# A change to a kernel

A Trainium2 kernel in raw Bass. Each change is traced through the code before it is run; then its result is given, and at the end why.

## The inputs

From the reference program:

~~~python
kernel_name = 'mk_gnn_preln_d4_gnn_r8_62d817'
~~~

The reference program's inputs, by name, type and shape:

~~~text
x: float32 [6250, 128]
src: int32 [106250]
dst: int32 [106250]
edge_type_4: int32 [106250]
edge_weight: float32 [106250]
L0_gnn_weight: float32 [128, 128]
L0_gnn_bias: float32 [128, 1]
L1_gnn_W: float32 [128, 128]
L1_gnn_att_src: float32 [4, 32]
L1_gnn_att_dst: float32 [4, 32]
L1_gnn_bias: float32 [128]
L2_gnn_WAl: float32 [4, 128, 128]
L2_gnn_WAr: float32 [4, 128, 128]
L2_gnn_bA: float32 [4, 128]
L2_gnn_WBl: float32 [4, 128, 128]
L2_gnn_WBr: float32 [4, 128, 128]
L2_gnn_bB: float32 [4, 128]
L2_gnn_Wlin: float32 [1024, 128]
L2_gnn_blin: float32 [128]
L3_gnn_W1: float32 [128, 128]
L3_gnn_b1: float32 [128]
L3_gnn_gamma1: float32 [128]
L3_gnn_beta1: float32 [128]
L3_gnn_W2: float32 [128, 128]
L3_gnn_b2: float32 [128]
L3_gnn_gamma2: float32 [128]
L3_gnn_beta2: float32 [128]
~~~

## The kernel

This version passes the check below. Parts that the changes do not touch are left out, as marked.

~~~python
import numpy as np
import concourse.bass as bass
from concourse import mybir
from contextlib import ExitStack
F32 = mybir.dt.float32
I32 = mybir.dt.int32
I16 = mybir.dt.int16
BF16 = mybir.dt.bfloat16
ALU = mybir.AluOpType
ACT = mybir.ActivationFunctionType
AX = mybir.AxisListType
P = 128
# ... lines 13 to 19 left out
def hold(eng, sem, value):
    eng.wait_ge(sem, value)
    if not isinstance(value, int):
        eng.nop(nofuse=True)
def program(nc, x, src, dst, etype, weight, w0, b0, w1, att_src, att_dst, b1,
            wal, war, ba, wbl, wbr, bb, wlin, blin,
            g1w, g1b, g1gamma, g1beta, g2w, g2b, g2gamma, g2beta, out):
    N, D = x.shape
    E = src.shape[0]
    NT4 = wal.shape[0]
    HEADS, DH = att_src.shape
    NB = -(-N // P)
    LASTN = N - (NB - 1) * P
    GB = 7
    NG = NB // GB
    assert NG * GB == NB
    CT = 4
    RING = 4
    RP, RK = 104, 8
    NT = RP * RK
    NCH = NT // CT
    NIT = NCH // RING
    assert NT * P >= E and NCH % RING == 0
    CE = CT * P
    FULLT = E // P
    TAILE = E - FULLT * P
    LASTK = FULLT - (RK - 1) * RP
    XW = D + HEADS
    MIN_NORM = 1e-15
    MAXNORM = float(np.float32(1.0) - np.float32(0.004))
    CLIP = float(np.float32(1.0 - 1e-7))
    EPS = 1e-5
    BIG = 1e30
    FAR = 2.0 ** 50
    LIF_T = 25
    SLOTS = 4
    REGS = 4
# ... lines 57 to 65 stand in the diff
    def dram(name, shape, dt=F32):
        return nc.dram_tensor(name, shape, dt, kind="Internal").ap()
    row_tabs = [dram(f"row_tab{k}", (NB * P, D)) for k in range(3)]
    gat_tab = dram("gat_tab", (NB * P, XW))
    typed_tab = dram("typed_tab", (NB * P * NT4, D))
    typed_b_tab = dram("typed_b_tab", (NB * P * NT4, D))
    list_dram = dram("list_dram", (NT * P, 2))
    gat_rows = dram("gat_rows", (NCH, P, CT * XW))
    dst_rows = dram("dst_rows", (NT * P,), I16)
    range_dram = [dram(f"range_dram{k}", (NCH, 2)) for k in range(2)]
    ctx = ExitStack()
    with ctx:
# ... lines 78 to 81 left out
        X = sb("X", [P, NB * D])
        H = sb("H", [P, NBP * D])
        T = sb("T", [P, NT * 2 * HEADS])
        ACC = sb("ACC", [P, NB * XW])
        EX = sb("EX", [P, NT * HEADS])
        IOTA = sb("IOTA", [P, NBP * P], I16)
# ... lines 88 to 90 left out
        SRCF = sb("SRCF", [P, NT])
        KEYF = sb("KEYF", [P, NT])
        DSTF = sb("DSTF", [P, NT])
        WF = sb("WF", [P, NT])
        PB = sb("PB", [P, NBP])
        IDENT = sb("IDENT", [P, P])
        LOWER = sb("LOWER", [P, P])
        RANGES = sb("RANGES", [1, REGS * NCH], I32)
        RANGES_SRC = sb("RANGES_SRC", [1, REGS * NCH], I32)
        REC = sb("REC", [P, 2 * NT])
        REC3 = REC[:, :].rearrange("p (t w) -> p t w", w=2)
        LIST_KEY, LIST_SRC = REC3[:, :, 0], REC3[:, :, 1]
        PLACE = sb("PLACE", [P, NT], I32)
        KCOL = sb("KCOL", [P, BUCKETS])
        CHUNK_AT = sb("CHUNK_AT", [P, 1])
        ONE = sb("ONE", [P, 1])
# ... lines 107 to 111 left out
        DINV = sb("DINV", [P, NB])
        IDX = sb("IDX", [P, RING * CT], I32)
        G = sb("GATHERED", [P, RING * CT * XW])
        G3 = G[:, :].rearrange("p (t f) -> p t f", f=XW)
# ... lines 116 to 121 left out
        ROWI = sb("ROWI", [P, RING * CE], I16)
        HT = ROWI[:, 0:2 * GB * P].bitcast(F32)
        SMALL = sb("SMALL", [P, 64])
# ... lines 125 to 128 left out
        WL2 = sb("WL2", [P, (2 * NT4 + 1) * D])
        VEC = sb("VEC", [P, 9 * D])
        YROW, B1R, BXR, GB1, GG1, GE1, GB2, GG2, GE2 = (VEC[:, k * D:(k + 1) * D] for k in range(9))
        ATT = EQ[:, D:3 * D]
        ACB = ACC[:, :].bitcast(BF16)
        PS = ctx.enter_context(nc.psum_tensor("PS", [P, 8 * 512], F32))
        def bank(k, n=1):
            return PS[:, 512 * k:512 * (k + n)]
        RI = T[0:RP, 0:3 * RK * P].bitcast(I32)
# ... lines 138 to 145 stand in the diff
        NB_STAGE, NB_HT = (ACC[:, 2048 + k * D:2048 + (k + 1) * D] for k in range(2))
        NB_TYPED = ACC[:, 0:NT4 * D]
        DR = ACC[0:RP, 0:2 * CE].bitcast(I32)
        WN = ACC[:, 2 * CE:2 * CE + 4 * NT4 * D]
        WT = ACC[:, 2 * CE + 4 * NT4 * D:2 * CE + 8 * NT4 * D]
        BROW = SCR[0:2 * NT4, 0:D]
        BCOL = SMALL[:, 0:2 * NT4]
        WLIN = T[:, 3 * RSZ:3 * RSZ + 2 * NT4 * D]
        W0N = EQ[:, 3 * D:4 * D]
        RANGEF = T[0:1, 4 * RSZ:4 * RSZ + 4 * NCH]
# ... lines 156 to 170 left out
        s_stored = sem("s_stored")
        s_out = sem("s_out")
        class Walk:
            def __init__(self, n, gathers=True, adds=True, rounds=0, gathered=None, like=None):
                self.free = sem(f"free_{n}")
# ... lines 176 to 179 left out
                self.gathered = gathered or [sem(f"gathered_{n}_{u}") for u in range(RING if gathers or adds else 0)]
# ... lines 181 to 195 left out
        kept = [sem(f"kept_{u}") for u in range(RING)]
        s_node = sem("s_node")
        a_src_kept = sem("a_src_kept")
# ... lines 199 to 210 left out
        counted, totals_ready, offsets_ready = sem("counted"), sem("totals_ready"), sem("offsets_ready")
        ranked, placed = sem("ranked"), sem("placed")
        s_pair_src, s_range_src = sem("s_pair_src"), sem("s_range_src")
        listed = [sem(f"listed_{k}") for k in range(2)]
        list_in = sem("list_in")
        nb_staged, nb_turned, nb_ht, nb_mm = (sem(f"nb_{n}") for n in ("staged", "turned", "ht", "mm"))
# ... lines 217 to 222 left out
        class Dense:
            def __init__(self, n, product=True):
                self.stage = sem(f"dense_stage_{n}")
                self.tr = sem(f"dense_tr_{n}")
                if product:
                    self.ht = sem(f"dense_ht_{n}")
                    self.mm = sem(f"dense_mm_{n}")
# ... lines 230 to 272 left out
        STAGE = G[:, 0:GB * D]
# ... lines 274 to 285 left out
        RUN = RK * P
# ... lines 287 to 290 left out
        MAXL = [H[0:RP, h * RUN:(h + 1) * RUN] for h in range(HEADS)]
        ENDS = SMALL[0:RP, 0:4 * HEADS]
# ... lines 293 to 296 left out
        def z_chunk(c):
            return Z[:, bass.ds(c * CT * HEADS, CT * HEADS)].rearrange("p (t h) -> p t h", h=HEADS)
# ... lines 299 to 306 left out
        SPK = [ACB[:, k * GB * D:(k + 1) * GB * D] for k in (10, 11)]
        IDB = WSB[:, :]
        SPIKES = PS[:, 0:1024].rearrange("p (a f) -> p a f", a=2)[:, :, 0:GB * D // 2]
# ... lines 310 to 337 left out
        def _(sp):
            def bcast(dst_, src_):
                n = src_.shape[0]
                sp.dma_start(dst_, src_.rearrange("(o n) -> o n", o=1).to_broadcast([P, n])).then_inc(s_in, 16)
# ... lines 342 to 379 left out
            with nc.allow_non_contiguous_dma(reason="two words per chunk"):
                sp.dma_start(range_dram[0].rearrange("(j p) t -> p j t", p=RP),
                             SMALL[0:RP, 24:28].rearrange("p (j t) -> p j t", t=2)).then_inc(s_drow, 16)
                sp.wait_ge(s_drow, 32)
                for k in range(2):
                    sp.dma_start(RANGEF[0:1, k * NCH:(k + 1) * NCH],
                                 range_dram[0][:, k:k + 1].rearrange("c o -> o c")).then_inc(s_drow, 16)
            sp.wait_ge(s_tab, 1)
            sp.dma_start(row_tabs[0].rearrange("(b p) f -> p b f", p=P), T3).then_inc(s_stored, 16)
            def store_groups(name, table, rows):
                for g in range(NG):
                    sp.wait_ge(n_out, norms[name] * NG + g + 1)
                    sp.dma_start(table[g * GB * P:(g + 1) * GB * P, :].rearrange("(b p) f -> p b f", p=P),
                                 group(rows, g)).then_inc(s_stored, 16)
            store_groups("l1", gat_tab, A3)
            sp.wait_ge(s_stored, 16 * (NG + 1))
            sp.dma_start(DST16, dst_rows.rearrange("(p e) -> p e", p=RP)).then_inc(dst_run_in, 16)
            def edge_row(c, u):
                hold(sp, walks["ga"].free, c + 1)
                sp.dma_start(ROWI[:, u * CE:(u + 1) * CE],
                             dst_rows[bass.ds(c * CE, CE)].rearrange("(o e) -> o e", o=1)
                             .to_broadcast([P, CE])).then_inc(row_in[u], 16)
            wk = walks["g1"]
            def keep_rows(i, last_):
                for u in range(RING):
# ... lines 405 to 407 left out
                    hold(sp, wk.gathered[u], 16 * CT * (i + 1))
                    sp.dma_start(gat_rows[bass.ds(c, 1)].rearrange("o p f -> p (o f)"),
                                 G[:, u * CT * XW:(u + 1) * CT * XW]).then_inc(kept[u], 16)
            for u in range(3):
                edge_row(u, u)
            with sp.Fori(0, NIT - 1) as i:
                keep_rows(i, False)
# ... lines 415 to 429 stand in the diff
                    hold(sp, v_made, c + 1)
                    sp.dma_start(G[:, u * CT * XW:(u + 1) * CT * XW],
                                 gat_rows[bass.ds(c, 1)].rearrange("o p f -> p (o f)")).then_inc(walks["gb"].gathered[u], 16)
            tv = typed_tab.rearrange("(n t) f -> n (t f)", t=NT4)
            with sp.Fori(0, NG) as g:
                for t in range(GB):
                    hold(sp, typed_made[t % 2], g * len(range(t % 2, GB, 2)) + (t // 2 + 2))
                    sp.dma_start(tv[bass.ds((g * GB + t) * P, P), :],
                                 typed_stage(t % SLOTS)).then_inc(typed_stored[t % SLOTS], 16)
            for k in range(2):
                sp.wait_ge(listed[k], 16 * (NT // 2))
            sp.dma_start(REC[:, :], list_dram.rearrange("(p r) w -> p (r w)", p=P)).then_inc(list_in, 16)
            tb = typed_b_tab.rearrange("(n t) f -> n (t f)", t=NT4)
            with sp.Fori(0, NB) as i:
                hold(sp, nb_made, i + 2)
                sp.dma_start(tb[bass.ds(i * P, P), :], NB_TYPED).then_inc(nb_stored, 16)
# ... lines 446 to 455 left out
        def _(pool):
            pool.memset(ONE[:, :], 1.0).then_inc(s_const, 1)
            pool.memset(IDENT[:, :], 0.0).then_inc(s_const, 1)
            pool.memset(LOWER[:, :], 1.0).then_inc(s_const, 1)
# ... lines 460 to 468 left out
            pool.iota(KCOL[:, :], pattern=[[1, BUCKETS]], base=0, channel_multiplier=0,
                      allow_small_or_imprecise_dtypes=True).then_inc(s_const, 1)
            pool.iota(CHUNK_AT[:, :], pattern=[[1, 1]], base=0, channel_multiplier=CE,
                      allow_small_or_imprecise_dtypes=True).then_inc(s_const, 1)
            def gather(wk, c, u, table, width, tiles=range(CT)):
                hold(pool, wk.free, c + 1)
                hold(pool, wk.idx, c + (wk.turn * NCH + 1))
                for t in tiles:
                    k = u * CT + t
                    rows = G3[:, k, 0:width]
                    pool.indirect_dma_start(out=rows, out_offset=None, in_=table,
                                            in_offset=bass.IndirectOffsetOnAxis(ap=IDX[:, k:k + 1], axis=0),
                                            ).then_inc(wk.gathered[u], 16)
            def walk(name, table, width):
                with pool.Fori(0, NIT) as i:
                    for u in range(RING):
# ... lines 485 to 492 stand in the diff
                    if t % BATCH == 0 and turn:
                        pool.wait_ge(listed[k], turn * (16 * BATCH))
                    pool.indirect_dma_start(out=list_dram,
# ... lines 496 to 502 stand in the diff
            pool.wait_ge(nb_stored, 16 * (NB + 1))
            walk("l2b", typed_b_tab, D)
            pool.wait_ge(s_stored, 16 * (2 * NG + 1))
            walk("l3a", row_tabs[1], D)
            pool.wait_ge(s_stored, 16 * (3 * NG + 1))
            walk("l3b", row_tabs[2], D)
        @block.tensor
        def _(pe):
            mm = nc.tensor.matmul
            pe.wait_ge(s_const, 9)
            pe.wait_ge(s_rows, 1)
            for a in range(4):
                for k in range(RK):
                    last = nc.tensor.transpose(bank(2 * a + k // 4)[:, (k % 4) * RP:(k % 4 + 1) * RP],
                                               RF[:, a * RSZ + k * P:a * RSZ + (k + 1) * P], IDENT[0:RP, 0:RP])
            last.then_inc(s_cols, 1)
# ... lines 519 to 522 left out
            nc.tensor.transpose(PS[:, 2560:2560 + 2 * NT4], BROW, IDENT[0:2 * NT4, 0:2 * NT4]).then_inc(s_wt, 1)
# ... lines 524 to 532 left out
            for k in range(2 * NT4):
                t, side = k % NT4, k // NT4
                last = mm(PS[:, 2560:2560 + D], BCOL[:, k:k + 1].to_broadcast([P, P]),
                          WLIN[:, (2 * t + side) * D:(2 * t + side + 1) * D], start=(k == 0), stop=(k == 2 * NT4 - 1))
            last.then_inc(s_wt, 1)
            pe.wait_ge(s_info, 1)
            def dense(name, count, w):
                k, F = denses[name], w.shape[1]
                pe.wait_ge(s_h, count)
                with pe.Fori(0, NG) as g:
                    hold(pe, dn.stage, g + (k * NG + 1))
                    for t in range(GB):
                        last = nc.tensor.transpose(PS[:, t * P:(t + 1) * P],
                                                   STAGE[:, t * D:(t + 1) * D], IDENT[:, :])
                    last.then_inc(dn.tr, 1)
                    hold(pe, dn.ht, g + (k * NG + 1))
                    hold(pe, dn.out, g + (k * (NG + 1) + 1))
                    for t in range(GB):
                        at = (2 + t // 3) * 512 + (t % 3) * F
                        last = mm(PS[:, at:at + F], HT[:, t * P:(t + 1) * P], w, start=True, stop=True)
                    last.then_inc(dn.mm, 1)
            def dense_groups(name, w):
                k, F = norms[name], w.shape[1]
                for g in range(NG):
                    pe.wait_ge(n_normed, k * NG + g + 1)
                    pe.wait_ge(dn.ht, (k + 1) * NG + g)
                    for t in range(GB):
                        last = nc.tensor.transpose(PS[:, t * P:(t + 1) * P],
                                                   H3[:, g * GB + t, :], IDENT[:, :])
                    last.then_inc(dn.tr, 1)
# ... lines 563 to 565 left out
                    for t in range(GB):
                        last = mm(product(g, t, F), HT[:, t * P:(t + 1) * P], w, start=True, stop=True)
                    last.then_inc(dn.mm, 1)
            read, blocks, block_values, others = ranges(pe, RING)
            def sums(rows, ready, k, p):
                pe.wait_ge(ready, k + 1)
                for t in range(CT):
                    r = rows(t)
                    last = mm(bank(p)[:, 0:r.shape[1]], onehot(p, t), r, start=(t == 0), stop=(t == CT - 1))
                return last
            def aggregate(name, rows_ready, rows, table=RANGES, parts=((NIT, None, None),), sets=1):
                wk = walks[name]
                def chunk(i, u, beside):
                    c = RING * i + u
                    rows_ready(i, u)
                    if sets == 1:
                        read(c, 0, table)
                    more, before, first = block_values(u % sets)
                    hold(pe, wk.added, c + 1)
                    sums(lambda t: rows(u, t), wk.onehot, c + wk.turn * NCH, u % 2).then_inc(wk.sums, 1)
                    with others(u % sets):
                        with pe.Fori(0, more) as w:
                            sums(lambda t: rows(u, t), wk.more_onehot, before + w, u % 2).then_inc(wk.more_sums, 1)
                        hold(pe, wk.more_added, before + more + 1)
                    if beside:
                        beside(i, u)
                start = 0
                for n, beside, after in parts:
                    with pe.Fori(0, n) as j:
                        for u in range(RING):
                            chunk(j + start, u, beside)
                    if after:
                        after()
                    start += n
            def gathered(name):
                return lambda i, u: hold(pe, walks[name].gathered[u], 16 * CT * (i + (walks[name].rounds * NIT + 1)))
            def gathered_row(u, t):
                return G3[:, u * CT + t, 0:D]
# ... lines 604 to 614 stand in the diff
                for t in range(CT):
                    last = mm(bank(k)[:, t * AW:(t + 1) * AW], onehots_[:, t * P:(t + 1) * P],
                              AMP[:, bass.ds(b * AW, AW)], start=True, stop=True)
                return last
            def spread_chunk(c, u):
                p = u % 2
                read(c, 0)
                more, before, first = block_values(0)
                hold(pe, scored, c + 1)
                hold(pe, ot_ready, c + 2)
                spread_block(2 + p, EQB[:, p * CE:(p + 1) * CE], first).then_inc(adm_ready, 1)
                with others(0):
                    with pe.Fori(0, more) as w:
# ... lines 628 to 640 stand in the diff
                    last = nc.tensor.transpose(PS[0:RP, h * RUN + k * P:h * RUN + (k + 1) * P],
                                               z_runs(h)[:, k, :], IDENT[:, :])
                last.then_inc(z_turned, 1)
            pe.wait_ge(ends_made, 1)
            for k in range(4):
                last = nc.tensor.transpose(PS[0:HEADS, k * RP:(k + 1) * RP], ENDS[:, k * HEADS:(k + 1) * HEADS],
                                           IDENT[0:RP, 0:RP])
            last.then_inc(ends_turned, 1)
            pe.wait_ge(carry_made, 1)
            for k in range(2):
                last = nc.tensor.transpose(PS[0:RP, 512 + k * HEADS:512 + (k + 1) * HEADS],
                                           CARRY_ROW[:, k * RP:(k + 1) * RP], IDENT[0:HEADS, 0:HEADS])
            last.then_inc(carry_turned, 1)
            for h in range(HEADS):
                pe.wait_ge(max_made, h + 1)
                for k in range(RK):
                    last = nc.tensor.transpose(runs_bank(h)[:, k // 4, k % 4, :], MAXL[h][:, k * P:(k + 1) * P],
                                               IDENT[0:RP, 0:RP])
                last.then_inc(max_turned, 1)
            aggregate("gb", lambda i, u: hold(pe, v_made, RING * i + (u + 1 + RING)),
                      lambda u, t: VX[:, u * CT + t, :])
            with pe.Fori(0, NG) as g:
                hold(pe, counts_out, g + 1)
                for t in range(LIF_T):
                    hold(pe, spk_ready, g * LIF_T + (t + 3))
                    for k in range(2):
                        last = mm(SPIKES[:, k, :], IDB, SPK[t % 2][:, k * (GB * D // 2):(k + 1) * (GB * D // 2)],
                                  start=(t == 0), stop=(t == LIF_T - 1))
                    last.then_inc(spk_counted, 1)
            pe.wait_ge(s_h, 2)
            with pe.Fori(0, NG) as g:
                hold(pe, dn2.stage, g + 1)
                hold(pe, c_out, g + 1)
                for t in range(GB):
                    last = nc.tensor.transpose(PS[:, t * P:(t + 1) * P], STAGE[:, t * D:(t + 1) * D], IDENT[:, :])
                last.then_inc(dn2.tr, 1)
# ... lines 677 to 682 left out
                for t in range(GB):
                    if t == 6:
                        hold(pe, typed_made[0], g * len(range(0, GB, 2)) + 2)
                    mm(bank(2 + t % 6), HT[:, t * P:(t + 1) * P], WL2[:, 0:NT4 * D],
                       start=True, stop=True).then_inc(dn2.mm, 1)
            def typed_b(i, u):
                if u == 0:
                    hold(pe, nb_staged, i + 1)
                    hold(pe, nb_ht, i + 1)
                    nc.tensor.transpose(bank(2)[:, 0:P], NB_STAGE, IDENT[:, :]).then_inc(nb_turned, 1)
                if u == 2:
                    hold(pe, nb_ht, i + 2)
                    hold(pe, nb_made, i + 1)
                    mm(bank(3), NB_HT, WL2[:, (NT4 + 1) * D:(2 * NT4 + 1) * D], start=True, stop=True).then_inc(nb_mm, 1)
# ... lines 697 to 703 left out
        def _(act):
# ... lines 705 to 709 left out
            def dense(dn, before, count):
                def stage(g):
                    cols_ = slice(0, GB * D) if isinstance(g, int) else bass.ds(g * GB * D, GB * D)
                    nc.scalar.activation(STAGE, H[:, cols_], ACT.Copy).then_inc(dn.stage, 1)
# ... lines 714 to 716 left out
                act.wait_ge(s_h, count)
# ... lines 718 to 722 left out
            def norm_groups(name, out_rows=None, scaled=False, relu=False):
                k = norms[name]
                def scale_rows(g):
                    if g < NG:
                        for b in range(g * GB, (g + 1) * GB):
                            last = nc.scalar.activation(H3[:, b, :], T3[:, b, :], ACT.Copy, scale=DINV[:, b:b + 1])
                        last.then_inc(n_biased, 1)
# ... lines 730 to 732 left out
                for step in range(NG + 3):
# ... lines 734 to 744 left out
                    if out_rows and 0 <= g < NG:
                        act.wait_ge(dn.tr, (k + 1) * NG + g + 1)
                        act.wait_ge(dn.mm, (k + 1) * NG + g)
                        nc.scalar.activation(HT[:, :], PS[:, 0:GB * D], ACT.Relu if relu else ACT.Copy).then_inc(dn.ht, 1)
                    g = step - 3
                    if out_rows and 0 <= g < NG:
                        act.wait_ge(dn.mm, (k + 1) * NG + g + 1)
                        out_rows(g).then_inc(n_out, 1)
            def attention_rows(g):
                F = D + 2 * HEADS
                for c0, c1, dest in ((0, XW, A3), (XW, F, AM[:, :].rearrange("p (b k) -> p b k", k=HEADS))):
# ... lines 756 to 759 left out
                    last = nc.scalar.activation(dest[:, g * GB + 6, :], product(g, 6, F, c0, c1), ACT.Copy)
                return last
            def scaled_rows(g):
                for t in range(GB):
                    last = nc.scalar.activation(T3[:, g * GB + t, :], product(g, t, D), ACT.Copy,
                                                scale=DINV[:, g * GB + t:g * GB + t + 1])
                return last
            def first_indices(wk, column):
                act.wait_ge(wk.free, RING)
                nc.scalar.activation(IDX[:, :], column[:, 0:RING * CT], ACT.Copy).then_inc(wk.idx, RING)
            def next_indices(wk, column, i, u):
                nc.scalar.activation(IDX[:, u * CT:(u + 1) * CT],
                                     column[:, bass.ds((RING * (i + 1) + u) * CT, CT)], ACT.Copy).then_inc(wk.idx, 1)
# ... lines 773 to 810 left out
            def onehot_rows(c, u, rows):
# ... lines 812 to 817 left out
                nc.scalar.activation(SCRB[:, CE:2 * CE], ROWI[:, u * CE:(u + 1) * CE], ACT.Abs,
                                     bias=NODE[:, bass.ds(first, 1)], scale=float(FAR)).then_inc(far_made, 1)
                hold(act, far_made, c + 1)
                hold(act, adm_ready, c + 1)
                nc.scalar.activation(EQB[:, p * CE:(p + 1) * CE], SCRB[:, CE:2 * CE], ACT.Relu,
                                     bias=ONE[:, :], scale=-1.0).then_inc(ot_ready, 1)
                with others(0):
                    hold(act, ot_ready, c + 2)
                    with act.Fori(0, more) as w:
                        hold(act, more_ot_ready, before + w + 1)
                        nc.scalar.activation(SCRB[:, CE:2 * CE], ROWI[:, u * CE:(u + 1) * CE], ACT.Abs,
                                             bias=NODE[:, bass.ds(within(first + w + 1, NB), 1)],
                                             scale=float(FAR)).then_inc(more_far_made, 1)
                        hold(act, more_far_made, before + w + 1)
                        hold(act, more_adm_ready, before + w + 1)
                        nc.scalar.activation(SCRB[:, 0:CE], SCRB[:, CE:2 * CE], ACT.Relu,
                                             bias=ONE[:, :], scale=-1.0).then_inc(more_ot_ready, 1)
                hold(act, ot_ready, c + 2)
                hold(act, more_ot_ready, before + more + 1)
                act.nop(nofuse=True).then_inc(walks["ga"].free, 1)
            def beside_scores(i, last_):
                for u in range(RING):
                    c = RING * i + u
                    if not (last_ and u >= 1):
                        onehot_rows(c + 3, (u + 3) % RING, 16 * (i + (1 if u == 0 else 2)))
                    if not last_:
                        hold(act, wk.gathered[u], 16 * CT * (i + 1))
                        next_indices(wk, SRCF, i, u)
# ... lines 846 to 851 left out
            with act.Fori(0, NIT) as i:
                for u in range(RING):
                    c = RING * i + u
                    hold(act, walks["gb"].free, c + 1)
                    nc.scalar.activation(VX[:, u * CT:(u + 1) * CT, D:XW], z_chunk(c), ACT.Exp).then_inc(ex_kept, 1)
# ... lines 857 to 860 left out
            with act.Fori(0, NG) as g:
                for t in range(LIF_T):
# ... lines 863 to 865 left out
                    nc.scalar.activation(OVER[t % 2], MEM[t % 2], ACT.Relu, bias=SMALL[:, 49:50]).then_inc(over_ready, 1)
# ... lines 867 to 871 left out
            def typed_even(g, last_):
                hold(act, dn2.tr, g + 1)
                nc.scalar.activation(HT[:, :], PS[:, 0:GB * D], ACT.Copy).then_inc(dn2.ht, 1)
                if not last_:
                    nc.scalar.activation(STAGE, H[:, bass.ds((g + 1) * GB * D, GB * D)], ACT.Copy).then_inc(dn2.stage, 1)
# ... lines 877 to 907 left out
        def _(dve):
# ... lines 909 to 915 left out
            def tt(o, a, b, op):
                step(v.tensor_tensor(o, a, b, op))
            def ts(o, a, s1, s2=None, op0=ALU.mult, op1=None):
                step(v.tensor_scalar(o, a, s1, s2, op0, op1) if op1 is not None
                     else v.tensor_scalar(o, a, s1, None, op0))
            def stt(o, a, s, b, op0, op1):
                step(v.scalar_tensor_tensor(out=o, in0=a, scalar=s, in1=b, op0=op0, op1=op1))
            def total(o, a, op=ALU.add):
                step(v.tensor_reduce(o, a, axis=AX.X, op=op))
# ... lines 925 to 943 left out
            two = SMALL[0:RP, 24:28].rearrange("p (j t) -> p t j", t=2)
# ... lines 945 to 974 left out
            def chunk_table(rows, table):
                first, count_, one, cum = (rows[:, m * NCH:(m + 1) * NCH] for m in range(4))
                PI = table[:, :].rearrange("p (c k) -> p k c", k=REGS)
                step(v.memset(one, 1.0))
                step(v.memset(table[:, :], 0))
                step(v.tensor_copy(PI[:, 0, :], count_))
                step(v.tensor_tensor_scan(cum, one, count_, 0.0, ALU.mult, ALU.add))
                tt(cum, cum, count_, ALU.subtract)
                step(v.tensor_copy(PI[:, 1, :], cum))
                step(v.tensor_copy(PI[:, 2, :], first))
# ... lines 985 to 1057 left out
            def copy_dense(name, F, places):
                k_ = denses[name]
                dve.sem_inc(dn.out, 1)
                with dve.Fori(0, NG) as g:
                    hold(dve, dn.mm, g + (k_ * NG + 1))
                    at = 2 * 512
                    for c0, c1, dest in places(g):
# ... lines 1065 to 1067 left out
                        last = v.tensor_copy(dest[:, 6, :], PS[:, at + 1024 + c0:at + 1024 + c1])
                    last.then_inc(dn.out, 1)
                dve.wait_ge(dn.out, (k_ + 1) * (NG + 1))
            def onehots(c, b, p, weights=None, column=DSTF):
# ... lines 1072 to 1077 left out
                for t in range(CT):
                    last = v.tensor_scalar(onehot(p, t), IOTA[:, bass.ds(b * P, P)], DSTF[:, bass.ds(c * CT + t, 1)],
                                           weights[:, bass.ds(c * CT + t, 1)], ALU.is_equal, ALU.mult)
                return last
            def all_added(wk, banks, table):
                dve.wait_ge(wk.added, NCH + banks)
                more, before, first = blocks(NCH - 1, table)
                hold(dve, wk.more_added, before + more + 1)
            def aggregate(name, result, F, weights=None, ahead=None, column=DSTF, table=RANGES,
                          parts=((NIT - 1, None, None),), sets=2):
                wk = walks[name]
                def add(b, p):
                    dest = result(b)
                    return v.tensor_tensor(dest, dest, bank(p)[:, 0:F], ALU.add)
                def chunks(i, last_, beside=None):
                    for u in range(RING):
                        c = RING * i + u
                        p = u % 2
                        if ahead:
                            ahead(i, c, u, last_)
                        if not (last_ and u == RING - 1):
                            if sets == 2:
                                read(c + 1, 1 - p, table)
                            onehots(c + 1, block_values((u + 1) % sets)[2], 1 - p, weights, column).then_inc(wk.onehot, 1)
                        more, before, first = block_values(u % sets)
                        hold(dve, wk.sums, c + (wk.turn * NCH + 1))
                        hold(dve, wk.added, c + 2)
                        add(first, p).then_inc(wk.added, 1)
                        with others(u % sets):
                            with dve.Fori(0, more) as w:
                                b = within(first + w + 1, NB)
                                onehots(c, b, p, weights, column).then_inc(wk.more_onehot, 1)
                                hold(dve, wk.more_sums, before + w + 1)
                                add(b, p).then_inc(wk.more_added, 1)
                        dve.nop(nofuse=True).then_inc(wk.free, 1)
                        if beside:
                            beside(i, u)
                dve.sem_inc(wk.added, 2)
                dve.sem_inc(wk.more_added, 1)
                if sets == 2:
                    read(0, 0, table)
                onehots(0, block_values(0)[2], 0, weights, column).then_inc(wk.onehot, 1)
                start = 0
                for n, beside, after in parts:
                    with dve.Fori(0, n) as j:
                        chunks(j + start, False, beside and (lambda i, u, j=j, beside=beside: beside(j, u)))
                    if after:
                        after()
                    start += n
                chunks(NIT - 1, True)
                all_added(wk, 2, table)
# ... lines 1129 to 1194 left out
            total(small(5), H3)
# ... lines 1196 to 1199 left out
            ts(small(9), small(18), CLIP, None, ALU.min)
            artanh(small(16), small(9))
            step(v.reciprocal(small(9), small(18)))
            tt(small(16), small(16), small(9), ALU.mult)
            tt(small(16), small(16), small(17), ALU.mult)
            tt(T3, T3, spread(small(16)), ALU.mult)
# ... lines 1206 to 1212 stand in the diff
            ask()
            ts(small(7), small(4), MIN_NORM, None, ALU.max)
            ask()
            step(v.reciprocal(small(9), small(7)))
            tt(small(17), small(6), small(9), ALU.mult)
            tt(small(18), small(17), small(4), ALU.mult)
# ... lines 1219 to 1224 left out
            stt(T3, A3[:, :, 0:D], 0.0, spread(small(16)), ALU.max, ALU.mult)
            ask()
            total(small(5), H3)
# ... lines 1228 to 1240 left out
            dve.sem_inc(walks["g1"].free, RING)
# ... lines 1242 to 1249 left out
            dve.sem_inc(walks["ga"].free, RING)
# ... lines 1251 to 1266 left out
            def at_edges(o, k):
                return v.tensor_reduce(o, bank(k)[:, 0:n * NP3].rearrange("p (t i k) -> p t k i", t=CT, i=NP3),
                                       axis=AX.X, op=ALU.add)
            def a_dst(c, u):
                read(c, u % 2)
                more, before, first = block_values(u % 2)
                AT3 = A_DST[:, bass.ds(c * n, n)].rearrange("p (t h) -> p t h", h=HEADS)
                hold(dve, adm_ready, c + 3)
                at_edges(AT3, 2 + u % 2).then_inc(scored, 1)
                with others(u % 2):
                    hold(dve, scored, c + 3)
                    with dve.Fori(0, more) as w:
                        hold(dve, more_adm_ready, before + w + 2)
                        hold(dve, more_scored, 2 * (before + w) + 2)
# ... lines 1281 to 1367 stand in the diff
            tt(Z, Z, A_DST, ALU.add)
            stt(Z, Z, 0.2, Z, ALU.mult, ALU.max)
            dve.sem_inc(z_made, 1)
            for h in range(HEADS):
                dve.wait_ge(z_turned, h + 1)
                step(v.tensor_tensor_scan(MAXL[h], RESET[:, 0:RUN], PS[0:RP, h * RUN:(h + 1) * RUN], -BIG,
# ... lines 1374 to 1405 left out
            for h in range(HEADS):
                dve.wait_ge(max_turned, h + 1)
                for b in range(2):
                    tt(z_runs(h)[:, 4 * b:4 * b + 4, :], z_runs(h)[:, 4 * b:4 * b + 4, :], runs_bank(h)[:, b, :, :], ALU.subtract)
# ... lines 1410 to 1412 left out
            def weigh(c, u, rows):
                hold(dve, wk.gathered[u], rows)
                hold(dve, ex_kept, c + 1)
                v.tensor_tensor(VX[:, u * CT:(u + 1) * CT, 0:D].rearrange("p t (h d) -> p t h d", h=HEADS),
                                G3[:, u * CT:(u + 1) * CT, 0:D].rearrange("p t (h d) -> p t h d", h=HEADS),
                                VX[:, u * CT:(u + 1) * CT, D:XW].rearrange("p t (h o) -> p t h o", o=1)
                                .to_broadcast([P, CT, HEADS, DH]), ALU.mult).then_inc(v_made, 1)
            def ahead(i, c, u, last_):
                if not (last_ and u == RING - 1):
                    weigh(c + 1, (u + 1) % RING, 16 * (i + (1 if u < RING - 1 else 2)))
# ... lines 1423 to 1430 stand in the diff
            tt(T3.rearrange("p b (h d) -> p b h d", h=HEADS),
               A3[:, :, 0:D].rearrange("p b (h d) -> p b h d", h=HEADS),
               SM[:, 0:NB * HEADS].rearrange("p (b h o) -> p b h o", h=HEADS, o=1)
               .to_broadcast([P, NB, HEADS, DH]), ALU.mult)
            tt(T3, T3, over(B1R, NB), ALU.add)
            step(v.tensor_copy(IDB, IDENT[:, :]))
# ... lines 1437 to 1444 left out
            with dve.Fori(0, NG) as g:
# ... lines 1446 to 1449 left out
                for t in range(LIF_T):
# ... lines 1451 to 1457 left out
                    for h in range(2):
                        hold(dve, lif, at + (2 + 4 * t + h))
                        v.scalar_tensor_tensor(out=half(NEG, h), in0=half(MEM[t % 2], h), scalar=1.0,
                                               in1=half(MEM[t % 2], h), op0=ALU.is_gt,
                                               op1=ALU.subtract).then_inc(lif, 1)
# ... lines 1463 to 1474 left out
            with dve.Fori(0, NG) as g:
                hold(dve, c_term, GB * (g + 1))
                v.tensor_copy(T[:, bass.ds(g * GB * D, GB * D)], PS[:, 0:GB * D]).then_inc(c_out, 1)
                for t in range(1, GB, 2):
# ... lines 1479 to 1481 left out
                    v.tensor_copy(typed_stage(k), bank(2 + t % 6)).then_inc(typed_made[1], 1)
# ... lines 1483 to 1485 left out
            dve.sem_inc(walks["l2"].free, RING)
# ... lines 1487 to 1496 left out
            dve.sem_inc(walks["l2b"].free, RING)
            dve.wait_ge(list_in, 16)
            aggregate("l2b", lambda b: X[:, bass.ds(b * D, D)], D, column=LIST_SRC, table=RANGES_SRC)
            def gcn(name):
                dve.sem_inc(walks[name].free, RING)
                dve.wait_ge(s_stored, 16 * ((norms[name] + 1) * NG + 1))
# ... lines 1503 to 1526 left out
~~~

## The check

Each version is built for the chip and then run in the instruction-level simulator with its race detector on. The run must end, and the outputs must be finite and agree with the reference within bounds. A version can fail by a data race, a semaphore race, a deadlock, NaN or inf, wrong values, a read of memory that it has not written, or a refusal by the build. The simulator fills memory that was never written with NaN and refuses most reads of bytes that still belong to an earlier tile.

## Change 1, to the kernel above

~~~diff
--- before.py
+++ after.py
@@ -57,9 +57,8 @@
     assert NB % SLOTS == 1
     BUCKETS = NIT
     assert NB <= BUCKETS - 2
-    COUNTS, RANKS = BUCKETS // RING, BUCKETS // 2
-    assert COUNTS * RING == BUCKETS and RANKS * 2 == BUCKETS and COUNTS + RANKS < NIT
     BATCH = 16
+    EARLY = 6 * BATCH
     assert NT % (2 * BATCH) == 0
     NBP = NB + 1
     NP3 = 3
@@ -138,8 +137,8 @@
         RF = H[0:RP, 0:4 * RK * P]
         RSZ = RK * P
         R16 = H[0:RP, 4 * RK * P:5 * RK * P].bitcast(I16)
-        SAME, BEFORE, PLACEF, BUCKET = (H[:, 2880 + k * NT:2880 + (k + 1) * NT] for k in range(4))
-        RANGEF_SRC = H[0:1, 4 * RK * P:4 * RK * P + 4 * NCH]
+        SAME, BEFORE, PLACEF, BUCKET = (EX[:, k * NT:(k + 1) * NT] for k in range(4))
+        RANGEF_SRC = H[0:1, 0:4 * NCH]
         TOTALS, ALLS, STARTS, ONES = (H[:, 1024 + k * BUCKETS:1024 + (k + 1) * BUCKETS] for k in range(4))
         OFFSETS, AT_OR_BEFORE = (H[:, 1024 + k * BUCKETS:1024 + (k + 1) * BUCKETS] for k in (4, 5))
         SELF = H[:, 2048:2048 + NT]
@@ -415,15 +414,6 @@
             keep_rows(NIT - 1, True)
             for u in range(RING):
                 sp.wait_ge(kept[u], 16 * NIT)
-            sp.wait_ge(placed, 1)
-            sp.wait_ge(s_pair_src, 1)
-            with nc.allow_non_contiguous_dma(reason="two words per chunk"):
-                sp.dma_start(range_dram[1].rearrange("(j p) t -> p j t", p=RP),
-                             SMALL[0:RP, 52:56].rearrange("p (j t) -> p j t", t=2)).then_inc(s_range_src, 16)
-                sp.wait_ge(s_range_src, 16)
-                for k in range(2):
-                    sp.dma_start(RANGEF_SRC[0:1, k * NCH:(k + 1) * NCH],
-                                 range_dram[1][:, k:k + 1].rearrange("c o -> o c")).then_inc(s_range_src, 16)
             with sp.Fori(0, NIT) as i:
                 for u in range(RING):
                     c = RING * i + u
@@ -485,8 +475,6 @@
                         gather(walks[name], RING * i + u, u, table, width)
             pool.wait_ge(s_stored, 16)
             walk("l0", row_tabs[0], D)
-            pool.wait_ge(s_stored, 16 * (NG + 1))
-            walk("g1", gat_tab, XW)
             def scatter(tiles):
                 for t in tiles:
                     turn, k = divmod(t // BATCH, 2)
@@ -496,7 +484,10 @@
                                             out_offset=bass.IndirectOffsetOnAxis(ap=PLACE[:, t:t + 1], axis=0),
                                             in_=REC[:, 2 * t:2 * t + 2], in_offset=None).then_inc(listed[k], 16)
             pool.wait_ge(placed, 1)
-            scatter(range(NT))
+            scatter(range(EARLY))
+            pool.wait_ge(s_stored, 16 * (NG + 1))
+            walk("g1", gat_tab, XW)
+            scatter(range(EARLY, NT))
             for k in range(SLOTS):
                 pool.wait_ge(typed_stored[k], 16 * (NG * len(range(k, GB, SLOTS)) + 1))
             walk("l2", typed_tab, D)
@@ -604,11 +595,11 @@
             dense("l0", 1, W0T[:, :])
             def bucket_starts():
                 pe.wait_ge(totals_ready, 1)
-                mm(bank(6)[:, 0:BUCKETS], LOWER[:, :], TOTALS, start=True, stop=True)
-                mm(bank(7)[:, 0:BUCKETS], ONE[:, :].to_broadcast([P, P]), TOTALS,
+                mm(bank(2)[:, 0:BUCKETS], LOWER[:, :], TOTALS, start=True, stop=True)
+                mm(bank(3)[:, 0:BUCKETS], ONE[:, :].to_broadcast([P, P]), TOTALS,
                    start=True, stop=True).then_inc(offsets_ready, 1)
             aggregate("l0", lambda i, u: hold(pe, weight_kept, RING * i + (u + 1)),
-                      lambda u, t: G3[:, u * CT + t, 0:D + 1])
+                      lambda u, t: G3[:, u * CT + t, 0:D + 1], parts=((NIT // 2, None, bucket_starts), (NIT // 2, None, None)))
             dense_groups("l1", W1X[:, :])
             AW = NP3 * HEADS
             def spread_block(k, onehots_, b):
@@ -628,13 +619,9 @@
                         hold(pe, more_ot_ready, before + w + 2)
                         hold(pe, more_scored, 2 * (before + w) + 1)
                         spread_block(4, SCRB[:, 0:CE], within(first + w + 1, NB)).then_inc(more_adm_ready, 1)
-            with pe.Fori(0, COUNTS) as i:
+            with pe.Fori(0, NIT) as i:
                 for u in range(RING):
                     spread_chunk(RING * i + u, u)
-            bucket_starts()
-            with pe.Fori(0, NIT - COUNTS) as j:
-                for u in range(RING):
-                    spread_chunk(RING * (j + COUNTS) + u, u)
             pe.wait_ge(z_made, 1)
             for h in range(HEADS):
                 for k in range(RK):
@@ -1206,7 +1193,74 @@
             dve.sem_inc(s_tab, 1)
             dve.sem_inc(walks["l0"].free, RING)
             step(v.memset(ACC[:, :], 0.0))
-            aggregate("l0", lambda b: ACC[:, bass.ds(b * XW, D + 1)], D + 1)
+            step(v.tensor_copy(SAME.bitcast(I32), SRCF[:, :]))
+            step(v.tensor_single_scalar(BEFORE.bitcast(I32), SAME.bitcast(I32), 7, ALU.logical_shift_right))
+            step(v.tensor_copy(BUCKET, BEFORE.bitcast(I32)))
+            step(v.memset(ONES, 1.0))
+            def bucket(j, u):
+                return 2 * j + u // 2
+            def same_bucket(k):
+                return v.tensor_scalar(SAME, BUCKET, KCOL[:, bass.ds(k, 1)], None, ALU.is_equal)
+            def count(j, u):
+                if u % 2 == 0:
+                    k = bucket(j, u)
+                    hold(dve, counted, 2 * k + 1)
+                    same_bucket(k).then_inc(counted, 1)
+                    hold(dve, counted, 2 * k + 2)
+                    v.tensor_reduce(TOTALS[:, bass.ds(k, 1)], SAME, axis=AX.X, op=ALU.add).then_inc(counted, 1)
+            def bucket_starts():
+                dve.wait_ge(counted, 2 * BUCKETS + 1)
+                dve.sem_inc(totals_ready, 1)
+                tt(SELF, SRCF[:, :], DSTF[:, :], ALU.is_equal)
+                ts(BEFORE, DSTF[:, :], 0.0, None, ALU.is_lt)
+                tt(SELF, SELF, BEFORE, ALU.max)
+                stt(SELF, SRCF[:, :], 1.0, SELF, ALU.add, ALU.mult)
+                tt(LIST_SRC, SRCF[:, :], SELF, ALU.subtract)
+                tt(SELF, DSTF[:, :], SRCF[:, :], ALU.subtract)
+                stt(SELF, SELF, float(NT4), KEYF[:, :], ALU.mult, ALU.add)
+                ts(LIST_KEY, SELF, 0.0, None, ALU.max)
+                step(v.memset(PLACEF, 0.0))
+                dve.wait_ge(offsets_ready, 1)
+                step(v.tensor_copy(ALLS, bank(3)[:, 0:BUCKETS]))
+                step(v.tensor_tensor_scan(STARTS, ONES, ALLS, 0.0, ALU.mult, ALU.add))
+                tt(STARTS, STARTS, ALLS, ALU.subtract)
+                stt(OFFSETS, STARTS, -1.0, bank(2)[:, 0:BUCKETS], ALU.add, ALU.add)
+                pair = SMALL[0:RP, 52:56].rearrange("p (j t) -> p j t", t=2)
+                for j in range(2):
+                    for t, last in ((0, 0.0), (1, CE - 1.0)):
+                        ts(SMALL[0:RP, 56:57], CHUNK_AT[0:RP, :], j * RP * CE + last, None, ALU.add)
+                        ts(AT_OR_BEFORE[0:RP, :], STARTS[0:RP, :], SMALL[0:RP, 56:57], None, ALU.is_le)
+                        total(SMALL[0:RP, 58 + t:59 + t], AT_OR_BEFORE[0:RP, :])
+                    ts(pair[:, j, 0:1], SMALL[0:RP, 58:59], -1.0, None, ALU.add)
+                    tt(pair[:, j, 1:2], SMALL[0:RP, 59:60], SMALL[0:RP, 58:59], ALU.subtract)
+                dve.sem_inc(s_pair_src, 1)
+                dve.sem_inc(ranked, 1)
+            def rank(j, u):
+                if u % 2 == 0:
+                    k = bucket(j, u)
+                    hold(dve, ranked, 4 * k + 1)
+                    same_bucket(k).then_inc(ranked, 1)
+                    hold(dve, ranked, 4 * k + 2)
+                    v.tensor_tensor_scan(BEFORE, ONE[:, :].to_broadcast([P, NT]), SAME, OFFSETS[:, bass.ds(k, 1)],
+                                         ALU.mult, ALU.add).then_inc(ranked, 1)
+                    hold(dve, ranked, 4 * k + 3)
+                    v.tensor_tensor(BEFORE, BEFORE, SAME, ALU.mult).then_inc(ranked, 1)
+                    hold(dve, ranked, 4 * k + 4)
+                    v.tensor_tensor(PLACEF, PLACEF, BEFORE, ALU.add).then_inc(ranked, 1)
+            def places():
+                dve.wait_ge(ranked, 4 * (BUCKETS - 2) + 1)
+                step(v.tensor_copy(SAME.bitcast(I32), PLACEF))
+                step(v.tensor_single_scalar(BEFORE.bitcast(I32), SAME.bitcast(I32), 7, ALU.logical_shift_right))
+                step(v.tensor_copy(BUCKET, BEFORE.bitcast(I32)))
+                stt(PLACEF, BUCKET, -float(P), PLACEF, ALU.mult, ALU.add)
+                stt(PLACEF, PLACEF, float(NT), BUCKET, ALU.mult, ALU.add)
+                step(v.tensor_copy(PLACE[:, :], PLACEF))
+                dve.sem_inc(placed, 1)
+                dve.wait_ge(s_range_src, 48)
+                chunk_table(RANGEF_SRC, RANGES_SRC)
+            dve.sem_inc(counted, 1)
+            aggregate("l0", lambda b: ACC[:, bass.ds(b * XW, D + 1)], D + 1,
+                      parts=((NIT // 2, count, bucket_starts), (NIT // 2 - 1, rank, places)))
             ts(small(12), A3[:, :, D], 1.0, None, ALU.add)
             ask()
             total(small(5), H3)
@@ -1281,87 +1335,15 @@
                         at_edges(MORE3, 4).then_inc(more_scored, 1)
                         hold(dve, more_scored, 2 * (before + w) + 3)
                         v.tensor_tensor(AT3, AT3, MORE3, ALU.add).then_inc(more_scored, 1)
-            step(v.tensor_copy(SAME.bitcast(I32), SRCF[:, :]))
-            step(v.tensor_single_scalar(BEFORE.bitcast(I32), SAME.bitcast(I32), 7, ALU.logical_shift_right))
-            step(v.tensor_copy(BUCKET, BEFORE.bitcast(I32)))
-            step(v.memset(ONES, 1.0))
-            def bucket(j, u):
-                return 2 * j + u // 2
-            def same_bucket(k):
-                return v.tensor_scalar(SAME, BUCKET, KCOL[:, bass.ds(k, 1)], None, ALU.is_equal)
-            def count(j, u):
-                k = RING * j + u
-                hold(dve, counted, 2 * k + 1)
-                same_bucket(k).then_inc(counted, 1)
-                hold(dve, counted, 2 * k + 2)
-                v.tensor_reduce(TOTALS[:, bass.ds(k, 1)], SAME, axis=AX.X, op=ALU.add).then_inc(counted, 1)
-            def bucket_starts():
-                dve.wait_ge(counted, 2 * BUCKETS + 1)
-                dve.sem_inc(totals_ready, 1)
-                tt(SELF, SRCF[:, :], DSTF[:, :], ALU.is_equal)
-                ts(BEFORE, DSTF[:, :], 0.0, None, ALU.is_lt)
-                tt(SELF, SELF, BEFORE, ALU.max)
-                stt(SELF, SRCF[:, :], 1.0, SELF, ALU.add, ALU.mult)
-                tt(LIST_SRC, SRCF[:, :], SELF, ALU.subtract)
-                tt(SELF, DSTF[:, :], SRCF[:, :], ALU.subtract)
-                stt(SELF, SELF, float(NT4), KEYF[:, :], ALU.mult, ALU.add)
-                ts(LIST_KEY, SELF, 0.0, None, ALU.max)
-                step(v.memset(PLACEF, 0.0))
-                dve.wait_ge(offsets_ready, 1)
-                step(v.tensor_copy(ALLS, bank(7)[:, 0:BUCKETS]))
-                step(v.tensor_tensor_scan(STARTS, ONES, ALLS, 0.0, ALU.mult, ALU.add))
-                tt(STARTS, STARTS, ALLS, ALU.subtract)
-                stt(OFFSETS, STARTS, -1.0, bank(6)[:, 0:BUCKETS], ALU.add, ALU.add)
-                pair = SMALL[0:RP, 52:56].rearrange("p (j t) -> p j t", t=2)
-                for j in range(2):
-                    for t, last in ((0, 0.0), (1, CE - 1.0)):
-                        ts(SMALL[0:RP, 56:57], CHUNK_AT[0:RP, :], j * RP * CE + last, None, ALU.add)
-                        ts(AT_OR_BEFORE[0:RP, :], STARTS[0:RP, :], SMALL[0:RP, 56:57], None, ALU.is_le)
-                        total(SMALL[0:RP, 58 + t:59 + t], AT_OR_BEFORE[0:RP, :])
-                    ts(pair[:, j, 0:1], SMALL[0:RP, 58:59], -1.0, None, ALU.add)
-                    tt(pair[:, j, 1:2], SMALL[0:RP, 59:60], SMALL[0:RP, 58:59], ALU.subtract)
-                dve.sem_inc(s_pair_src, 1)
-                dve.sem_inc(ranked, 1)
-            def rank(j, u):
-                if u % 2 == 0:
-                    k = 2 * j + u // 2
-                    hold(dve, ranked, 4 * k + 1)
-                    same_bucket(k).then_inc(ranked, 1)
-                    hold(dve, ranked, 4 * k + 2)
-                    v.tensor_tensor_scan(BEFORE, ONE[:, :].to_broadcast([P, NT]), SAME, OFFSETS[:, bass.ds(k, 1)],
-                                         ALU.mult, ALU.add).then_inc(ranked, 1)
-                    hold(dve, ranked, 4 * k + 3)
-                    v.tensor_tensor(BEFORE, BEFORE, SAME, ALU.mult).then_inc(ranked, 1)
-                    hold(dve, ranked, 4 * k + 4)
-                    v.tensor_tensor(PLACEF, PLACEF, BEFORE, ALU.add).then_inc(ranked, 1)
-            def places():
-                dve.wait_ge(ranked, 4 * BUCKETS + 1)
-                step(v.tensor_copy(SAME.bitcast(I32), PLACEF))
-                step(v.tensor_single_scalar(BEFORE.bitcast(I32), SAME.bitcast(I32), 7, ALU.logical_shift_right))
-                step(v.tensor_copy(BUCKET, BEFORE.bitcast(I32)))
-                stt(PLACEF, BUCKET, -float(P), PLACEF, ALU.mult, ALU.add)
-                stt(PLACEF, PLACEF, float(NT), BUCKET, ALU.mult, ALU.add)
-                step(v.tensor_copy(PLACE[:, :], PLACEF))
-                dve.sem_inc(placed, 1)
-            def beside_scores(n, start, beside):
-                with dve.Fori(0, n) as j:
-                    for u in range(RING):
-                        i = j + start
-                        c = RING * i + u
-                        a_dst(c, u)
-                        hold(dve, wk.gathered[u], 16 * CT * (i + 1))
-                        v.tensor_copy(z_chunk(c), G3[:, u * CT:(u + 1) * CT, D:XW]).then_inc(a_src_kept, 1)
-                        hold(dve, a_src_kept, c + 1)
-                        hold(dve, kept[u], 16 * (i + 1))
-                        dve.nop(nofuse=True).then_inc(wk.free, 1)
-                        if beside:
-                            beside(j, u)
-            dve.sem_inc(counted, 1)
-            beside_scores(COUNTS, 0, count)
-            bucket_starts()
-            beside_scores(RANKS, COUNTS, rank)
-            places()
-            beside_scores(NIT - COUNTS - RANKS, COUNTS + RANKS, None)
+            with dve.Fori(0, NIT) as i:
+                for u in range(RING):
+                    c = RING * i + u
+                    a_dst(c, u)
+                    hold(dve, wk.gathered[u], 16 * CT * (i + 1))
+                    v.tensor_copy(z_chunk(c), G3[:, u * CT:(u + 1) * CT, D:XW]).then_inc(a_src_kept, 1)
+                    hold(dve, a_src_kept, c + 1)
+                    hold(dve, kept[u], 16 * (i + 1))
+                    dve.nop(nofuse=True).then_inc(wk.free, 1)
             dve.wait_ge(scored, NCH + 2)
             more, before, first = blocks(NCH - 1)
             hold(dve, more_scored, 2 * (before + more) + 2)
@@ -1423,8 +1405,6 @@
             dve.sem_inc(wk.free, RING)
             weigh(0, 0, 16)
             aggregate("gb", lambda b: ACC[:, bass.ds(b * XW, XW)], XW, None, ahead)
-            dve.wait_ge(s_range_src, 48)
-            chunk_table(RANGEF_SRC, RANGES_SRC)
             DEN = SM[:, 0:NB * HEADS].rearrange("p (b h) -> p b h", h=HEADS)
             ts(DEN, A3[:, :, D:XW], 1e-16, None, ALU.add)
             step(v.reciprocal(DEN, DEN))
~~~

### Trace

1. Hunks in order.
 - Constants: COUNTS and RANKS go; EARLY = 6·16 = 96 arrives.
 - Views: SAME, BEFORE, PLACEF, BUCKET move from H to EX; RANGEF_SRC moves to H[0:1, 0:4·NCH].
 - sync queue: a block goes that waits on `placed` and `s_pair_src`, stores SMALL[0:RP, 52:56] to range_dram[1], and loads RANGEF_SRC, with three increments of `s_range_src`.
 - pool: the wait for gat_tab and walk "g1" move after `scatter(range(EARLY))`; the remaining scatter follows g1.
 - PE: bucket_starts uses banks 2 and 3 instead of 6 and 7 and runs mid-way in "l0"; spread_chunk becomes one loop.
 - DVE, l0: count, bucket_starts, rank and places move beside aggregate "l0". places() gains `dve.wait_ge(s_range_src, 48)` and chunk_table.
 - DVE, ga: plain loop of NIT trips.
 - DVE, gb: the s_range_src wait and chunk_table go.

2. Sizes. NT = 104·8 = 832, NCH = 208, NIT = 52, BUCKETS = 52. EX is NT·HEADS wide, and the four views need 4·832 = 3328 columns. Does HEADS reach 4? RANGEF ends at 4·1024 + 832 = 4928 columns of T, whose width is 1664·HEADS, so HEADS is at least 3. For each head, PE writes PS[0:RP, h·1024 : (h+1)·1024] out of 4096 columns, so HEADS is at most 4. DH·HEADS = D with NT4·D in one bank favours 4, in which case the views fill EX exactly.

3. RANGEF_SRC covers H columns 0 to 831. TOTALS starts at 1024, the sixth table ends at 1024 + 312 = 1336, and SELF spans 2048 to 2879. These do not overlap one another. RF shares those bytes, but its transposes belong to setup, before `s_cols`.

4. Counting, first trip: `dve.sem_inc(counted, 1)` makes counted 1, and j = 0, u = 0 gives k = 0, hold 1, then SAME, hold 2, then TOTALS column 0, leaving 3. u = 2 gives k = 1. Middle trip j = 13: k = 26 and 27, first hold 53. Last trip j = 25: k = 50 and 51, after which counted is 1 + 2·52 = 105. `dve.wait_ge(counted, 2 * BUCKETS + 1)` wants 105, so the count is right.

5. Could PE and DVE block each other at the mid-point? PE runs 26 trips (chunks 0 to 103) and then waits for totals_ready. DVE finishes the adds of those same chunks, having already issued the one-hot of chunk 104, and increments totals_ready. PE then multiplies into banks 2 and 3 and attaches offsets_ready to the second matmul. The Trainium skill says matmuls complete in program order, so that one increment covers both. DVE reads bank(3) and bank(2) after `dve.wait_ge(offsets_ready, 1)`. Aggregate l0 touches banks 0 and 1 only, so no bank is shared in that window. dense "l0" used banks 2 to 4, and its copies end with `dve.wait_ge(dn.out, ...)` before the aggregate.

6. Ranking: the second part runs 25 trips with two buckets each, so k = 0 to 49. ranked starts at 1; trip 0 leaves 9, middle trip 12 (k = 24, 25) leaves 105, and the last trip leaves 201. `dve.wait_ge(ranked, 4 * (BUCKETS - 2) + 1)` is 4·50 + 1 = 201. Are buckets 50 and 51 lost? `assert NB <= BUCKETS - 2` means node block numbers stop at 49, so they are empty.

7. What does places() wait for after PLACE is written? It runs `dve.sem_inc(placed, 1)`, then `dve.wait_ge(s_range_src, 48)`. In the old code the producers were the sync queue's store (16) followed by its two loads (2·16), exactly 48. Those are the lines that the third hunk deletes:
 `SMALL[0:RP, 52:56]....then_inc(s_range_src, 16)` and
 `range_dram[1][:, k:k + 1]....then_inc(s_range_src, 16)`.
 No added line in any hunk increments s_range_src.

8. Could another printed queue supply it? The sync block still has a similar sequence on range_dram[0], but that increments `s_drow`. Pool increments gathered and listed semaphores; PE and ACT as printed never name s_range_src. An unseen increment would be unchanged text, and would have been in addition to the 48 that the old block delivered alone; none is assumed. s_pair_src is likewise left with an increment and no printed waiter. The value therefore stays 0 and the wait of 48 is never met.

9. What stops as a result? places() is the `after` of the second part, so DVE halts after 51 trips, before `chunks(NIT - 1, True)`. `added` then stops at 2 + 204 = 206. PE's chunk 204 needs 205 and chunk 205 needs 206, but chunk 206 needs 207; the one-hot for chunk 205 is also never issued. PE stalls in l0. Nothing that DVE awaits can be released by those queues.

10. The pool move. After l0, pool waits on `placed`, which is incremented before the bad wait. Gather 207 of l0 needs free 208, and RING + 51·4 = 208 is available, so pool reaches scatter and issues tiles 0 to 95: turns 0 to 2 for each of two semaphores. LIST_KEY, LIST_SRC and PLACE were written by DVE before `placed`. It then waits for `16 * (NG + 1)` on s_stored, which needs the l1 stores behind the stalled DVE.

11. Would reading RANGEF_SRC unwritten come first? chunk_table's copy of count_ reads H row 0, but it sits behind the impossible wait on the same in-order queue, so it is not reached. The single ga loops on PE and DVE keep the same 208 chunks. The contents of `step`, `ask` and the l0 ACT work are left out; no fault is placed there.

12. Weighing: counting, ranking and PSUM use come out consistent. The wait on s_range_src at 48 has lost all its increments, on every schedule, during the first aggregation. The forecast is a hang with DVE at that wait, ahead of any question of stale ranges or values.

Verdict before the run: it deadlocks (chance of passing: 3 in 100).

### Result

The version deadlocked.

~~~text
DeadlockException: Deadlock detected!
simulate(): machine quiescent with 40 timeline(s) still parked — deadlock:
  core 0 I-102: parked on SemWait { wait: SyncWait { sync_type: semaphore, id: 250, ant_name: Some("n_out"), wait_mode: sem_ge_imm, wait_value: Some(1), wait_reg: None }, receive_overhead_ns: 0 }
  core 0 I-3926: parked on SemWait { wait: SyncWait { sync_type: semaphore, id: 123, ant_name: Some("onehot_l0"), wait_mode: sem_ge_reg, wait_value: None, wait_reg: Some("PE_tmp_3903") }, receive_overhead_ns: 29 }
[cut]
~~~

## Trying a fix

Step 7 found it: `s_range_src` lost its 48. The message's `n_out` wait of 1 is sync at `store_groups`, and `onehot_l0` is PE in `sums`, both behind DVE; the rest is cut. The repair restores the producers ahead of `store_groups`, since placing them later would still deadlock.

~~~diff
--- before.py
+++ after.py
@@ -386,4 +386,12 @@
             sp.wait_ge(s_tab, 1)
             sp.dma_start(row_tabs[0].rearrange("(b p) f -> p b f", p=P), T3).then_inc(s_stored, 16)
+            sp.wait_ge(s_pair_src, 1)
+            with nc.allow_non_contiguous_dma(reason="two words per chunk"):
+                sp.dma_start(range_dram[1].rearrange("(j p) t -> p j t", p=RP),
+                             SMALL[0:RP, 52:56].rearrange("p (j t) -> p j t", t=2)).then_inc(s_range_src, 16)
+                sp.wait_ge(s_range_src, 16)
+                for k in range(2):
+                    sp.dma_start(RANGEF_SRC[0:1, k * NCH:(k + 1) * NCH],
+                                 range_dram[1][:, k:k + 1].rearrange("c o -> o c")).then_inc(s_range_src, 16)
             def store_groups(name, table, rows):
                 for g in range(NG):
~~~

One store and two loads supply 16 + 32 = 48 after `s_pair_src`, which DVE raises before ranking, so no cycle remains. The loads write H columns 0 to 415, clear of TOTALS at 1024, and `placed` is not needed because BEFORE now lies in EX. The remaining risk is a left-out user of EX or H during l0, which the hang could have hidden; a pass is likely. Chance of passing: 85 in 100.

The patched version passed the check.

The run confirms that 48 can now arrive and that the left-out users of EX and H do no harm in the simulator; the patched version was not run on a chip. The patch cures the fault and gives up no printed overlap. Moving only the wait and `chunk_table` back to after "gb" would not do, since no increment of `s_range_src` would remain; nor would it do with the block restored as in the patch, since `MAXL[0]` is written over H columns 0 to 1023, and so over `RANGEF_SRC`, before then.

## Why change 1 failed

The rule comes from the code: a wait needs increments that can reach its value, from instructions that do not themselves stand behind that wait. Before the change the sync block stood ahead of the "gb" loads and VectorE waited only after "gb". A chip would hang too; the Trainium skill's page on debugging hangs lists unsatisfiable semaphore waits as a cause.

The trace in hindsight. The forecast was right. Steps 7 and 8 decided it, and steps 9 and 10 give the stalls that followed. The recounts in steps 4 and 6 hold: 105, 9, 105 and 201.

Step 2's "favours 4" for HEADS can be made firm: ACT copies `PS[:, 0:GB * D]` into `HT`, whose width is GB * P, so D is 128, and 3 does not divide it. Step 8 rests partly on left-out lines, in assuming no unseen increment. The patched version keeps the moved count, rank and scatter work and the EX views, so the doubt over left-out users of those views closes for the simulator only. The doubt over step 8 closes because adding the block alone ends the deadlock.

To carry over. When a wait is moved earlier and its producer block is deleted or moved, recount the increments that remain, and check that the producer's new place on its in-order queue does not lie behind a wait that the moved wait itself holds up.
